# A change to a kernel

A Trainium2 kernel in raw Bass. Each change is traced through the code before it is run; then its result is given, and at the end why.

## The inputs

From the reference program:

~~~python
kernel_name = 'mk_conv_seq_d2_conv_nhwc64_r4_99efa2'
~~~

The reference program's inputs, by name, type and shape:

~~~text
x: float32 [4, 64, 64, 16]
L0_conv_g1: float32 [16]
L0_conv_b1: float32 [16]
L0_conv_g2: float32 [16]
L0_conv_b2: float32 [16]
L0_conv_w_te: float32 [16, 32]
L0_conv_b_te: float32 [32]
L0_conv_w_fc: float32 [64, 64]
L0_conv_b_fc: float32 [64]
L0_conv_w_tp: float32 [32, 16]
L0_conv_b_tp: float32 [16]
L0_conv_w_fe: float32 [16, 32]
L0_conv_b_fe: float32 [32]
L0_conv_w_dw: float32 [3, 3, 1, 32]
L0_conv_b_dw: float32 [32]
L0_conv_w_fp: float32 [32, 16]
L0_conv_b_fp: float32 [16]
L1_conv_w_hidden: float32 [16, 192]
L1_conv_w_qkv: float32 [3, 3, 192, 192]
L1_conv_w_out: float32 [64, 16]
L1_conv_ln1_scale: float32 [16]
L1_conv_ln1_bias: float32 [16]
L1_conv_ln2_scale: float32 [64]
L1_conv_ln2_bias: float32 [64]
~~~

## The kernel

This version passes the check below. Parts that the changes do not touch are left out, as marked.

~~~python
from contextlib import ExitStack
import numpy as np
import concourse.bass as bass
from concourse import mybir
F32, BF16 = mybir.dt.float32, mybir.dt.bfloat16
ACT = mybir.ActivationFunctionType
ALU = mybir.AluOpType
AX = mybir.AxisListType
P = 128
NB, S, C = 4, 64, 16
G2 = NB // 2
H0 = 32
U = S // 2 + 1
S2 = S + 2
HID = 192
CH = HID // 3
# ... lines 17 to 23 left out
UV = U * S
EPS0, EPS1 = 1e-3, 1e-6
NX = 4
NW = S // NX
WJ = NX + 2
KW = WJ * C + WJ
WARM = 7
FPN = 96
def columns(*sizes):
    at, place = 0, {}
    for name, n in sizes:
# ... lines 35 to 46 stand in the diff
                    ("bfe", H0), ("dw", 3 * NX * H0), ("wfp", FPN), ("wo", 2 * C), ("b_tp", C), ("b_fp", C), ("hid", 2 * H0))
def constants():
    first, more, taps = np.zeros((P, NFIRST)), np.zeros((P, NMORE)), np.zeros((C, NTAPC))
    def put(name, a):
        for place, k in ((FIRST, first), (MORE, more), (TAPC, taps)):
            if name in place:
                lo, hi = place[name]
                k[:a.shape[0], lo:hi] = a.reshape(a.shape[0], hi - lo)
# ... lines 55 to 72 stand in the diff
    sel = np.zeros((2, NB, 2, C, NB, C))
    for r in range(2):
        for b in range(NB):
            sel[r, b, r, :, b, :] = np.eye(C)
    put("selre", sel[0].reshape(P, S))
    put("selim", sel[1].reshape(P, S))
    put("nselim", -sel[1].reshape(P, S))
# ... lines 80 to 102 left out
    put("fq", np.tile(np.concatenate([fr, fi, fr, fi]).T, (2, 1)))
    put("fk", np.tile(np.concatenate([fr, fi, fi, fr]).T, (2, 1)))
    pair = (np.arange(32) >= len(slots))[:, None]
    put("inv4", np.concatenate([ir, np.where(pair, ii, -ir), np.where(pair, 0, ii), np.where(pair, 0, ii)]))
    put("rep", np.concatenate([np.tile(np.eye(C), (1, WJ)), np.zeros((C, WJ))], 1))
    put("onessel", np.concatenate([np.zeros((C, WJ * C)), np.ones((C, WJ))], 1))
    put("one1", np.concatenate([np.zeros((1, WJ * C)), np.ones((1, WJ))], 1))
    ones = np.zeros((WJ, NW, NB, S2))
    for j in range(WJ):
        for t in range(NW):
            if 0 <= NX * t - 1 + j < S:
                ones[j, t, :, 1:S + 1] = 1
    return [a.astype(np.float32) for a in (first, more, taps, ones.reshape(WJ, -1))]
def laid_out(i):
    w = np.zeros((P, NWTS), np.float32)
# ... lines 118 to 125 stand in the diff
        put("fc2", i["L0_conv_w_fc"][0:H0], at=2 * H0 * r)
    copies = {"g1": 8, "b_fc": 2, "b_dw": 4, "ln1_scale": 8, "ln1_bias": 8, "ln2_scale": 2, "ln2_bias": 2}
    for n, v in enumerate(VECS):
        a = i[("L1_conv_" if v.startswith("ln") else "L0_conv_") + v]
        put("vecs", np.tile(a, copies.get(v, 1))[:, None], at=n)
    for q in range(4):
        put("tp", i["L0_conv_w_tp"], H0 * q, C * (q % 2))
# ... lines 133 to 150 left out
def two_blocks(nc, x, weights, wqkv, first, more, taps, ones_rows, norm2, out):
    with ExitStack() as ctx:
        def sb(name, shape, dtype=F32):
            return ctx.enter_context(nc.sbuf_tensor(name, shape, dtype))
        def sem(name):
            return ctx.enter_context(nc.semaphore(name))
        psum = ctx.enter_context(nc.psum_tensor("psum", [P, 8 * 512], F32))
        bank = [psum[:, 512 * i:512 * i + 512] for i in range(8)]
        padded = nc.dram_tensor("padded", (SLOTS, C, NB, 8 * S2), F32, kind="Internal").ap()
        parts = nc.dram_tensor("parts", (NB, 8, 3, C, 8 * S2), BF16, kind="Internal").ap()
        kf, km, kt, wt = sb("kf", [P, NFIRST]), sb("km", [P, NMORE]), sb("kt", [C, NTAPC]), sb("wt", [P, NWTS])
        def const(name, rows=P):
            for place, k in ((FIRST, kf), (MORE, km), (TAPC, kt), (WTS, wt)):
                if name in place:
                    lo, hi = place[name]
                    return k[0:min(rows, k.shape[0]), lo:hi]
        def vec(name, rows=P):
            n = WTS["vecs"][0] + VECS.index(name)
            return wt[0:rows, n:n + 1]
        xt = sb("xt", [P, G2, S, C])
        x1 = sb("x1", [P, G2, S, C])
        x2 = sb("x2", [P, G2, S, C])
        xc = sb("xc", [P, G2, S, C])
        sq = sb("sq", [P, G2, S, C])
# ... lines 175 to 181 stand in the diff
        arena = sb("arena", [P, 4 * UW])
        sp = arena[:, 0:UV]
# ... lines 184 to 199 stand in the diff
        wq = sb("wq", [HID // 2, 2, TAPS, HID])
        wfold = x2[:, 0, :, :].rearrange("p x c -> p (x c)")[:, 0:2 * HID]
        w9 = sb("w9", [C, 2, HID])
        w9s = sb("w9s", [C, 3, HID], BF16)
        wc = sb("wc", [P, HID])
        wc9 = sb("wc9", [P, HID], BF16)
        tr9 = sb("tr9", [P, 2, 3, 10, S2], BF16)
# ... lines 207 to 214 left out
        kh, pr = spare[:, 0:1024], spare[:, 1024:2048]
        yt = spare[:, 2048:4096].rearrange("p (i e n) -> p i e n", i=4, e=2)
# ... lines 217 to 221 left out
        ot = xt
# ... lines 223 to 228 left out
        v_turned = kh.rearrange("p (i e n) -> p i e n", i=2, e=2)
        ld_x0 = [sem(f"ld_x0{h}") for h in range(2)]
        ld_x1, ld_first, ld_more, ld_taps, ld_w, ld_q, ld_ones = map(
            sem, "ld_x1 ld_first ld_more ld_taps ld_w ld_q ld_ones".split())
        ready0, zero9, tr_zero = sem("ready0"), sem("zero9"), sem("tr_zero")
        smix_done, te_mm, dw_w_mm, wc_mm, wfold_ready, w9_ready, w9_split, wc_ld = map(
            sem, "smix_done te_mm dw_w_mm wc_mm wfold_ready w9_ready w9_split wc_ld".split())
        fe_ready, mix_ready, wdw_ready, wo_ready = map(sem, "fe_ready mix_ready wdw_ready wo_ready".split())
# ... lines 237 to 243 stand in the diff
        dw_mm, gelu2, fp_mm, x2_done = sem("dw_mm"), sem("gelu2"), sem("fp_mm"), sem("x2_done")
        tr_mm, tr_ev = sem("tr_mm"), sem("tr_ev")
        st_dma = [sem(f"st_dma{b}") for b in range(NB)]
        st9_dma = [sem(f"st9_dma{b}") for b in range(NB)]
        part_act, part_dve = sem("part_act"), sem("part_dve")
        im_first, im_second = sem("im_first"), sem("im_second")
        im_ld = [[sem(f"im_ld{b2}{th}") for th in range(2)] for b2 in range(2)]
# ... lines 251 to 271 stand in the diff
            return bank[(0, 1, 2, 5, 6)[n]]
        def ht_bank(m):
            return bank[3 if m == 3 else 6]
        def w_evac(copy, j):
            g, t4 = divmod(j, 4)
            src = bank[t4][0:WJ * C, :].rearrange("p (t b y) -> p t b y", t=4, b=2)
            return copy(uw[0:WJ * C, 4 * t4:4 * t4 + 4, 2 * g:2 * g + 2, 1:S + 1], src)
# ... lines 279 to 296 left out
        def chunk_landed(engine, n):
            g, th, b2, _, _ = where(n)
            if n == 0:
                engine.wait_ge(im_first, 16 * FIRST_LOADS)
# ... lines 301 to 306 left out
        def gather_into(copy, dst, src, e, n):
            g, th, b2, p, yh = where(n)
# ... lines 309 to 317 left out
        def unit_cols(u):
            w, p = divmod(u, 2)
            x0 = 32 * (w % 2) + 16 * p
            return w // 2, slice(x0, x0 + 16)
# ... lines 322 to 338 left out
            return bank[6 if i == 13 else 7]
        def unit_bank(u):
            return bank[7 if u < 5 else (4, 5, 6)[u - 5]]
        def fin_of(u):
# ... lines 343 to 348 stand in the diff
        @block.sync
        def _(sp_):
            xin = x.rearrange("(g b) y x c -> g (b y) x c", g=G2)
            for h in range(2):
                sp_.dma_start(xt[:, 0, xs(h)], xin[0][:, xs(h), :]).then_inc(ld_x0[h], 16)
            sp_.dma_start(xt[:, 1], xin[1]).then_inc(ld_x1, 16)
            sp_.dma_start(wt[:, :], weights).then_inc(ld_w, 16)
            sp_.dma_start(km[:, :], more).then_inc(ld_more, 16)
            sp_.dma_start(wq[:, :, :, :].rearrange("p q t n -> p q (t n)"), wqkv).then_inc(ld_q, 16)
            sp_.dma_start(ln2[:, :, :].rearrange("p i c -> p (i c)"), norm2).then_inc(ld_n2, 16)
            sp_.wait_ge(wfold_ready, 1)
            for t in range(FULL):
# ... lines 361 to 363 left out
                sp_.dma_start(wc[row:row + C, :], wfold[32 * j:32 * j + C, HID * e:HID * e + HID]).then_inc(wc_ld, 16)
            sp_.wait_ge(w9_split, 1)
            for r, (_, part) in enumerate(SPLIT):
                sp_.dma_start(wc9[C * r:C * r + C, :], w9s[:, part, :]).then_inc(wc_ld, 16)
            sp_.wait_ge(m2_mm, 5)
            sp_.dma_start(uw[WJ * C:KW, :, :, :].rearrange("p t b y -> p (t b y)"), ones_rows).then_inc(ld_ones, 16)
            def store_padded(b):
                g, b2 = divmod(b, 2)
                sp_.wait_ge(tr_ev, 2 * (g + 1))
# ... lines 373 to 375 left out
            def store_parts(b):
                sp_.wait_ge(part_dve, parts_ready(b))
# ... lines 378 to 381 left out
            def load_taps(b, t0, t1, done):
                at, w = S2 * t0, S2 * (t1 - t0) - 2
                sp_.wait_ge(st_dma[b], 16 * PAD_STORES)
                slots = padded.rearrange("s c b n -> (s c) b n")
                for dy, (row, n) in enumerate(GROUPS):
                    dst = ui[row:row + n, 1 - b % 2].rearrange("p x t y -> p x (t y)")[:, :, at:at + w]
                    src = bass.AP(padded.tensor, slots[0:1, b, dy + at:dy + at + w].offset, [[NB * 8 * S2, n], [C * NB * 8 * S2, 8], [1, w]])
                    sp_.dma_start(dst, src).then_inc(done, 16)
            def load_last(b, t0, t1, done):
                at, w = S2 * t0, S2 * (t1 - t0) - 2
                sp_.wait_ge(st9_dma[b], 16 * PART_STORES)
                rows = parts[b].rearrange("s i c n -> (i c) s n")
                for row, n in GROUPS:
                    dst = ui9[row:row + n, 1 - b % 2].rearrange("p x t y -> p x (t y)")
                    sp_.dma_start(dst[:, :, at:at + w], rows[0:n, :, 2 + at:2 + at + w]).then_inc(done, 16)
            def load_tap():
                slots = padded.rearrange("s c b n -> (s c) b n")
                src = bass.AP(padded.tensor, slots[2 * C:2 * C + 1, 0, 2:2 * S2].offset, [[NB * 8 * S2, C], [C * NB * 8 * S2, 8], [1, 2 * S2 - 2]])
                sp_.wait_ge(w_mm, 8)
                sp_.dma_start(tap_rows.rearrange("p x t y -> p x (t y)")[:, :, 0:2 * S2 - 2], src).then_inc(im_first, 16)
# ... lines 402 to 411 left out
            sp_.wait_ge(fp_mm, 8)
# ... lines 413 to 420 left out
            for th in range(2):
                for b2 in range(2):
                    sp_.wait_ge(tiled, 8 * th + 4 * b2 + 4)
                    sp_.wait_ge(tiled9, 8 * th + 4 * b2 + 4)
                    load_chunk(1, th, b2)
            ov = out.rearrange("(g b) y x c -> g (b y) x c", g=G2)
            for u in range(8):
                g, cols = unit_cols(u)
                sp_.wait_ge(out_add, u + 1)
                sp_.dma_start(ov[g, :, cols, :], ot[:, g, cols, :]).then_inc(out_st, 16)
            sp_.wait_ge(out_st, 16 * 8)
        @block.gpsimd
        def _(pool):
            pool.memset(eps[:, 0:1], EPS0).then_inc(ready0, 1)
            pool.memset(eps[:, 1:2], EPS1).then_inc(ready0, 1)
            pool.memset(ht[:, U:U + 8, :], 0.0).then_inc(ready0, 1)
            pool.memset(zp[:, :, 0:S2:S2 - 1, :], 0.0).then_inc(zp_zero, 1)
# ... lines 438 to 445 stand in the diff
                return const(name).rearrange("p (a c) -> p a c", a=1).broadcast_to([P, S // 2, C])
            pool_links = [0]
            def pool_link(ins_):
                ins_.then_inc(pool_chain, 1)
                pool_links[0] += 1
                pool.wait_ge(pool_chain, pool_links[0])
            def split(left, a, part, signal):
                pool_link(pool.tensor_copy(part[0], a))
                pool_link(pool.tensor_tensor(left, a, part[0], ALU.subtract))
                pool_link(pool.tensor_copy(part[1], left))
                pool.tensor_tensor(part[2], left, part[1], ALU.subtract).then_inc(signal, 1)
            pool.wait_ge(w9_ready, 1)
            split(w9[:, 1, :], w9[:, 0, :], [w9s[:, i, :] for i in range(3)], w9_split)
            for g in range(G2):
                for h in range(2):
                    pool.wait_ge(centred, half_no(0, g, h))
                    pool.tensor_tensor(xt[:, g, xs(h)], xt[:, g, xs(h)], per_channel("b_tp"), ALU.add).then_inc(xb_done, 1)
            pool.wait_ge(m2_mm, 5)
            pool.memset(uw[0:WJ * C, :, :, 0:S2:S2 - 1], 0.0).then_inc(uw_zero, 1)
            for g in range(G2):
                for h in range(2):
                    pool.wait_ge(z_done, half_no(1, g, h))
                    pool.tensor_tensor(x1[:, g, xs(h)], x1[:, g, xs(h)], per_channel("b_fp"), ALU.add).then_inc(x1b_done, 1)
# ... lines 469 to 471 left out
            def gate(i):
# ... lines 473 to 476 left out
                pool.tensor_tensor(y, y, v_of(i), ALU.mult).then_inc(gated, 1)
# ... lines 478 to 480 left out
            pool.wait_ge(o_squared, 15)
            pool.tensor_tensor(groups(oc[:, 2]), groups(oc[:, 2]), v_of(14), ALU.mult).then_inc(weighed, 1)
            pool.wait_ge(qkv_ev, 32)
            for e in range(2):
# ... lines 485 to 490 stand in the diff
            act.dma_start(kt[:, :], taps).then_inc(ld_taps, 16)
            tables = []
            def load_table(func):
                act.activation(eps[:, 2 + len(tables):3 + len(tables)], eps[:, 0:1], func)
                tables.append(func)
            def square(k, g, halves=(0, 1)):
                for h in halves:
                    act.wait_ge(centred, half_no(k, g, h))
                    act.activation(sq[:, g, xs(h)], xc[:, g, xs(h)], ACT.Square).then_inc(squared, 1)
            def deviation(k, g, halves=(0, 1)):
                for h in halves:
                    act.wait_ge(var_sum, half_no(k, g, h))
                    act.activation(st[:, g, 2, xs(h)], st[:, g, 1, xs(h)], ACT.Sqrt, bias=eps[:, k // 2:k // 2 + 1],
                                   scale=1.0 / C).then_inc(sd_done, 1)
            def part(g, i, b2):
                if i == 0:
# ... lines 507 to 510 left out
                    act.copy(part_of(0, b2), tr[:, g, b2, 1:9, 1:S + 1]).then_inc(part_act, 1)
                else:
                    act.wait_ge(part_dve, 4 * g + b2 + 1)
                    act.copy(part_of(1, b2), left_of(g, b2)).then_inc(part_act, 1)
# ... lines 515 to 520 left out
            def gather9(n):
                chunk_landed(act, n)
                if n >= 2:
                    act.wait_ge(qkv_mm, n - 1)
                    gather_into(act.copy, tile9, ui9_pairs, 4, n).then_inc(tiled9, 1)
                else:
                    gather_tap(act.copy, n).then_inc(tiled9, 1)
            act.wait_ge(ready0, 2)
# ... lines 529 to 568 stand in the diff
                    square(1, 0, (0,))
                act.wait_ge(i1_mm, j + 1)
                act.copy(yy[:, j].rearrange("p q x -> p (q x)"), bank[j][:, :]).then_inc(i1_act, 1)
            deviation(1, 0, (0,))
            square(1, 0, (1,))
            deviation(1, 0, (1,))
            act.wait_ge(m2_mm, 5)
            for h in range(2):
                act.wait_ge(w_mm, h + 1)
                w_evac(act.copy, h).then_inc(w_act, 1)
                square(1, 1, (h,))
            deviation(1, 1)
            for j in (2, 3):
                act.wait_ge(w_mm, j + 1)
                w_evac(act.copy, j).then_inc(w_act, 1)
            load_table(ACT.Gelu)
            for g in range(G2):
                if g == 1:
                    load_table(ACT.Gelu)
                for j in range(4 * g, 4 * g + 4):
# ... lines 589 to 596 left out
                    act.activation(gd_of(j), bank[4 + j % 4][:, :].rearrange("p (t b y) -> p t b y", t=4, b=2),
                                   ACT.Gelu, bias=vec("b_dw")).then_inc(gelu2, 1)
# ... lines 599 to 673 left out
            turned(12)
            o_square_half(0)
            o_square_half(1)
            turned(13)
# ... lines 678 to 689 stand in the diff
        def _(dve):
            done = [0]
            def link(ins_):
                ins_.then_inc(chain, 1)
                done[0] += 1
                dve.wait_ge(chain, done[0])
# ... lines 696 to 700 left out
            def spread(g, h, src):
                dve.scalar_tensor_tensor(out=xc[:, g, xs(h)], in0=bc(st[:, g, 0, xs(h)]), scalar=-1.0 / C, in1=src[:, g, xs(h)],
                                         op0=ALU.mult, op1=ALU.add).then_inc(centred, 1)
            def variance(k, g, halves=(0, 1)):
                for h in halves:
                    dve.wait_ge(squared, half_no(k, g, h))
                    dve.tensor_reduce(out=st[:, g, 1, xs(h)], in_=sq[:, g, xs(h)], axis=AX.X, op=ALU.add).then_inc(var_sum, 1)
            def normalise(k, g, dst, halves=(0, 1)):
                for h in halves:
                    dve.wait_ge(sd_done, half_no(k, g, h))
                    link(dve.reciprocal(st[:, g, 3, xs(h)], st[:, g, 2, xs(h)]))
                    dve.tensor_tensor(dst[:, xs(h)], xc[:, g, xs(h)], bc(st[:, g, 3, xs(h)]), ALU.mult).then_inc(z_done, 1)
            def split(g, i, images=(0, 1)):
                dve.wait_ge(tr_mm, 2 * g + 2)
                for b2 in images:
                    dve.wait_ge(part_act, 4 * g + 2 * i + b2 + 1)
                    if i == 0:
                        dve.tensor_tensor(left_of(g, b2), tr[:, g, b2, 1:9, 1:S + 1], part_of(0, b2), ALU.subtract).then_inc(part_dve, 1)
                    else:
                        dve.tensor_tensor(part_of(2, b2), left_of(g, b2), part_of(1, b2), ALU.subtract).then_inc(part_dve, 1)
            def bordered(g):
                for i in range(2):
                    dve.wait_ge(tr_mm, 2 * g + i + 1)
                    dve.tensor_scalar(tr[:, g, :, 1 + 4 * i:5 + 4 * i, 1:S + 1], tr_bank(g, i)[:, :].rearrange("p (t b y) -> p b t y", t=4, b=2),
                                      vec("ln1_scale"), vec("ln1_bias"), ALU.mult, ALU.add).then_inc(tr_ev, 1)
# ... lines 726 to 734 left out
            dve.wait_ge(ld_x1, 16)
            centre(1, 0, xt)
            normalise(0, 0, planes(0).rearrange("p c x -> p x c"))
# ... lines 738 to 744 stand in the diff
                dve.wait_ge(f2_mm, n + 1)
                dve.tensor_copy(sp[:, spans(n)], f2_bank(n)[:, 0:spans(n).stop - spans(n).start]).then_inc(f2_ev, 1)
            for n in range(5):
                w = spans(n).stop - spans(n).start
                dve.wait_ge(m2_mm, n + 1)
                dve.tensor_copy(hc[:, spans(n)], bank[2][:, 0:w]).then_inc(m2_ev, 1)
                if n >= 1:
                    dve.wait_ge(ht_mm, n)
                    dve.tensor_copy(ht[:, 8 * n - 8:8 * n, :].rearrange("p u n -> p (u n)"), ht_bank(n - 1)[:, :]).then_inc(ht_ev, 1)
            dve.wait_ge(ht_mm, 5)
            dve.tensor_copy(ht[:, 32, :], ht_bank(4)[:, 0:S]).then_inc(ht_ev, 1)
# ... lines 756 to 758 left out
            dve.tensor_tensor(wdw[:, :, :, :].rearrange("p a b h -> p (a b) h"), const("dw", KW).rearrange("p (a h) -> p a h", h=H0),
                              bank[7][0:KW, 0:H0].rearrange("p (a h) -> p a h", a=1).broadcast_to([KW, 3 * NX, H0]), ALU.mult).then_inc(wdw_ready, 1)
            def x1_add(j):
                g, xh = divmod(j, 2)
                cols = slice(32 * xh, 32 * xh + 32)
                dve.wait_ge(i2_mm, j + 1)
                dve.tensor_tensor(x1[:, g, cols, :], x1_bank(j)[:, :].rearrange("p (c x) -> p x c", c=C),
                                  xt[:, g, cols, :], ALU.add).then_inc(x1_done, 1)
# ... lines 767 to 827 left out
            def o_sum(i):
                dve.wait_ge(o_mm, i + 1)
                dve.tensor_reduce(out=stat[:, i % 2, 0, :], in_=groups(o_bank(i)), axis=AX.X, op=ALU.add).then_inc(o_summed, 1)
            def o_centre(i):
                if i >= 3:
                    dve.wait_ge(yt_mm, i - 2)
                dve.wait_ge(o_summed, i + 1)
                dve.scalar_tensor_tensor(out=groups(oc[:, i % 3]), in0=per_group(stat[:, i % 2, 0, :]), scalar=-1.0 / CH, in1=groups(o_bank(i)),
                                         op0=ALU.mult, op1=ALU.add).then_inc(o_centred, 1)
            def o_centre_half(e):
                src, total = o_half(e).rearrange("p (t c) -> p t c", t=4), stat[:, 1, 0, 4 * e:4 * e + 4]
                dve.wait_ge(o_mm, 16 + e)
                dve.tensor_reduce(out=total, in_=src, axis=AX.X, op=ALU.add).then_inc(o_summed, 1)
                dve.wait_ge(yt_mm, 13)
# ... lines 842 to 844 left out
            def o_variance(i):
                dve.wait_ge(o_squared, i + 1 if i < 15 else 17)
                dve.tensor_reduce(out=stat[:, i % 2, 1, :], in_=groups(oq if i < 15 else oq_last), axis=AX.X, op=ALU.add).then_inc(o_var, 1)
            def o_scale(i):
                y, s = groups(oc[:, i % 3]), stat[:, i % 2]
                dve.wait_ge(o_sd, i + 1)
                link(dve.reciprocal(s[:, 3, :], s[:, 2, :]))
                dve.tensor_tensor(y, y, per_group(s[:, 3, :]), ALU.mult).then_inc(o_norm, 1)
            def o_scale_last(i, pieces):
                y, s = groups(oc[:, i % 3]), stat[:, i % 2]
                dve.wait_ge(o_sd, i + 1)
                link(dve.reciprocal(s[:, 3, :], s[:, 2, :]))
# ... lines 857 to 868 stand in the diff
                    o_centre(s - 2)
                    o_variance(s - 2)
                if s == 0:
# ... lines 872 to 894 left out
            o_centre_half(0)
            o_centre_half(1)
            o_variance(14)
# ... lines 898 to 907 stand in the diff
            mm = pe.matmul
            def keep_warm(times, a, free=6, cols=512):
                for _ in range(times):
                    mm(bank[free][:, 0:cols], a[:, 0:P], a[:, 0:cols], start=True, stop=True)
            pe.wait_ge(ready0, 3)
# ... lines 913 to 920 stand in the diff
                pe.wait_ge(fe_ready, 2)
                mm(bank[7][0:KW, 0:H0], const("rep", C), feg[:, :], start=True, stop=False)
                mm(bank[7][0:KW, 0:H0], brep[:, :], const("fe", C), start=False, stop=False)
                mm(bank[7][0:KW, 0:H0], const("one1", 1), const("bfe", 1), start=False, stop=True).then_inc(dw_w_mm, 1)
            def conv_weights():
                pe.wait_ge(ld_q, 16)
                hid = const("hid", HID // 2).rearrange("p (q n) -> p q n", q=2)
                for j in range(4):
                    for q in range(2):
                        mm(bank[6][32 * j:32 * j + 32, 0:2 * HID], hid[:, q, :], wq[:, q, 2 * j:2 * j + 2, :].rearrange("p t n -> p (t n)"),
                           start=(q == 0), stop=(q == 1))
                for q in range(2):
                    last = mm(bank[5][0:32, 0:HID], hid[:, q, :], wq[:, q, FULL, :], start=(q == 0), stop=(q == 1))
# ... lines 934 to 973 stand in the diff
                    mix_bias(3)
            def ht_step(m):
                pe.wait_ge(m2_ev, m + 1)
                if m == 0:
                    pe.wait_ge(gelu1, MIX_BANKS.index(6) + 1)
                elif m == 3:
                    pe.wait_ge(gelu1, 15)
                else:
                    pe.wait_ge(ht_ev, min(m, 3))
# ... lines 983 to 986 left out
                last.then_inc(ht_mm, 1)
            def mix2(n):
                w = spans(n).stop - spans(n).start
                pe.wait_ge(gelu1, NB * n + NB)
                if n >= 1:
                    pe.wait_ge(m2_ev, n)
# ... lines 993 to 1018 stand in the diff
                    ht_step(n - 2)
            mix2(4)
            ht_step(3)
            ht_step(4)
            pe.wait_ge(ht_ev, 5)
            pe.wait_ge(ready0, 3)
            def inverse_x(g):
                for j in range(2 * g, 2 * g + 2):
                    for c in range(8):
                        for b2 in range(2):
                            col = C * (2 * g + b2) + 8 * (j % 2) + c
                            for part in range(2):
                                at = 64 * b2 + 32 * part
# ... lines 1032 to 1034 left out
            def inverse_y(g):
                pe.wait_ge(i1_dve, 1)
                pe.wait_ge(i1_act, 1 + 2 * g)
                for j in range(2 * g, 2 * g + 2):
                    cols = slice(32 * (j % 2), 32 * (j % 2) + 32)
                    src = yy[:, 2 * g:2 * g + 2, :, cols].rearrange("p j q x -> p (j q) x")
                    mm(x1_bank(j)[:, :], const("e2"), src, start=True, stop=True).then_inc(i2_mm, 1)
# ... lines 1042 to 1124 left out
            def forward(i):
# ... lines 1126 to 1129 left out
                for part, name, signal in ((1, "fk", fk_mm), (0, "fq", f_mm)):
                    for q in range(2):
                        rows = slice(64 * q, 64 * q + 64)
                        src = qkv[i % 4][rows, :, :, CH * part:CH * part + CH].rearrange("p e t c -> p (e t) c")
                        last = mm(bank[2 + 2 * part + q][:, :], const(name)[rows], src, start=True, stop=True)
                    last.then_inc(signal, 1)
            def forward_half(e):
# ... lines 1137 to 1139 left out
                for part, name in enumerate(("fq", "fk")):
                    for q in range(2):
                        rows = slice(64 * q, 64 * q + 64)
# ... lines 1143 to 1158 left out
            def turn(i):
                if i == 0:
                    pe.wait_ge(tr_ev, 4)
                else:
# ... lines 1163 to 1165 left out
                    elif i < 12 and unit_after(i - 1) is not None:
                        pe.wait_ge(pj_ev, unit_after(i - 1) + 1)
# ... lines 1168 to 1170 left out
                last.then_inc(yt_mm, 1)
            def turn_v(i):
# ... lines 1173 to 1178 left out
                last.then_inc(vt_mm, 1)
            def turn_last(i, ts, to, n):
# ... lines 1181 to 1183 left out
                last.then_inc(last_mm, 1)
            def unit(u):
                p = u % 2
                pe.wait_ge(yt_ev, 4 * (u // 2) + p + 3)
                if 1 <= u < 5:
                    pe.wait_ge(pj_ev, u)
                for b2 in range(2):
                    for e in range(2):
                        q = 2 * b2 + e
                        last = mm(unit_bank(u)[32 * q:32 * q + 32, 0:256], const("wo"), yt[:, 2 * b2 + p, e, :], start=True, stop=True)
                last.then_inc(pj_mm, 1)
            def unit_first(u):
# ... lines 1196 to 1210 stand in the diff
                if s >= 1:
                    forward(s - 1)
                u = unit_after(s - 4)
# ... lines 1214 to 1226 left out
            inverse_half(0)
            turn(12)
            inverse_half(1)
            unit(5)
# ... lines 1231 to 1247 stand in the diff
        'L1_conv_ln1_bias', 'L1_conv_ln2_scale', 'L1_conv_ln2_bias']
def kernel(**inputs):
    import concourse.bacc as _bacc
    from concourse.bass_utils import run_bass_kernel_spmd as _run
# ... lines 1252 to 1254 left out
    first, more, taps, ones = constants()
# ... lines 1256 to 1261 left out
~~~

## The check

Each version is built for the chip and then run in the instruction-level simulator with its race detector on. The run must end, and the outputs must be finite and agree with the reference within bounds. A version can fail by a data race, a semaphore race, a deadlock, NaN or inf, wrong values, a read of memory that it has not written, or a refusal by the build. The simulator fills memory that was never written with NaN and refuses most reads of bytes that still belong to an earlier tile. The race detector takes semaphore waits and drains, with what follows from them, as order. Queue order serves between TensorE's matmuls and transposes, except in the row-tile case below; on another engine it does not order a compute instruction's write after an earlier compute instruction's read, whatever the distance. It also counts as data races, when nothing orders them, two engines on one PSUM bank and 32-partition quadrant, reads included; two matmuls from different row tiles of one tiling mode into one bank and quadrant; and two Pool instructions in which different Q7 cores both read or both write the same 16 partitions, the cores being counted from each operand's start partition. A wait on an engine's compute instruction covers its earlier compute instructions. Most reads of SBUF or PSUM bytes last written under another tensor's name are refused, padding included.

## Change 1, to the kernel above

~~~diff
--- before.py
+++ after.py
@@ -35,12 +35,13 @@
         place[name] = (at, at + n)
         at += n
     return place, at
-FIRST, NFIRST = columns(("f1c", 2 * U), ("f1s", 2 * U), ("mask", 2 * NB), ("sign", 1))
-MORE, NMORE = columns(("dre", S), ("dim", S), ("selre", S), ("selim", S), ("nselim", S), ("ev", 2 * S), ("e2", P), ("ident", P),
+FIRST, NFIRST = columns(("f1a", 4 * U), ("f1b", 4 * U), ("mask", 2), ("sign", 1))
+MORE, NMORE = columns(("dre", S), ("selre", S), ("selim", S), ("nselim", S), ("ev", 2 * S), ("e2", P), ("ident", P),
                       ("fq", P), ("fk", P), ("inv4", CH))
 TAPC, NTAPC = columns(("rep", KW), ("onessel", KW), ("one1", KW))
-QUADS = (0, 2, 1, 3)
 MIX_BANKS = (7, 3, 4, 0, 1, 5, 6, 7, 3, 4, 0, 1, 5, 7, 3, 4, 0, 1, 5, 7)
+F1_GROUPS = [(g, slice(c, min(c + n, C))) for g in range(G2) for c, n in ((0, 3), (3, 3), (6, 3), (9, 3), (12, 2), (14, 2))]
+F1_VECTOR, F1_SCALAR = (4, 5, 6, 8, 10), (0, 1, 2, 3, 7, 9, 11)
 SPLIT = [(d, w) for w in range(3) for d in range(3) if (d, w) != (2, 2)]
 VECS = "b_te b1 g1 b_fc g2 b2 b_dw ln1_scale ln1_bias ln2_scale ln2_bias".split()
 WTS, NWTS = columns(("teT", NB * C), ("te", H0), ("fc", 4 * H0), ("fc2", 4 * H0), ("vecs", len(VECS)), ("tp", 2 * C), ("fe", H0),
@@ -55,18 +56,14 @@
     n = np.arange(S)
     th = 2 * np.pi * np.outer(n, np.arange(U)) / S
     eye2 = np.eye(2)
-    put("f1c", np.einsum("ab,yu->aybu", eye2, np.cos(th)).reshape(P, 2 * U))
-    put("f1s", np.einsum("ab,yu->aybu", eye2, -np.sin(th)).reshape(P, 2 * U))
+    put("f1a", np.einsum("ab,ryu->aybru", eye2, [np.cos(th), -np.sin(th)]).reshape(P, 4 * U))
+    put("f1b", np.einsum("ab,ryu->aybru", eye2, [-np.sin(th), -np.cos(th)]).reshape(P, 4 * U))
     ph = 2 * np.pi * np.outer(n, n) / S
     co, si = np.cos(ph), np.sin(ph)
     put("dre", np.concatenate([co, si]))
-    put("dim", np.concatenate([-si, co]))
-    mask = np.zeros((2, NB, C, 2, NB))
-    for b in range(NB):
-        mask[:, b, :, 0, b] = 1
-        mask[0, b, :, 1, b] = 1
-        mask[1, b, :, 1, b] = -1
-    put("mask", mask.reshape(P, 2 * NB))
+    mask = np.ones((NB, 2, C, 2))
+    mask[:, 1, :, 1] = -1
+    put("mask", mask.reshape(P, 2))
     sign = np.ones((P, 1))
     sign[3 * H0:] = -1
     put("sign", sign)
@@ -118,8 +115,8 @@
     def put(name, a, row=0, at=0):
         lo = WTS[name][0] + at
         w[row:row + a.shape[0], lo:lo + a.shape[1]] = a
-    for b in range(NB):
-        put("teT", i["L0_conv_w_te"].T, at=C * b)
+    for r in range(2):
+        put("teT", i["L0_conv_w_te"].T, at=3 * C * r)
     put("te", i["L0_conv_w_te"])
     for r in range(2):
         put("fc", i["L0_conv_w_fc"][H0 * r:H0 * r + H0], at=2 * H0 * r)
@@ -175,7 +172,6 @@
         zp = sb("zp", [P, G2, S2, C])
         st = sb("st", [P, G2, 4, S])
         spec = sb("spec", [P, 2 * UV])
-        f1 = spec[:, 0:UV].rearrange("p (u b c) -> p u b c", u=U, b=NB)
         hc = spec[:, UV:2 * UV]
         tr = sb("tr", [P, G2, 2, 10, S2])
         UW = S * S2
@@ -184,16 +180,16 @@
         gl = arena[:, 2176:2176 + 4096].rearrange("p (i b n) -> p i b n", i=2, b=NB)
         ht = arena[:, 6272:6272 + 4096].rearrange("p (u n) -> p u n", u=S)
         yy = arena[:, 10368:10368 + 2048].rearrange("p (j q x) -> p j q x", j=4, q=8)
+        f1 = arena[:, 12416:12416 + 2 * UV].rearrange("p (u b r c) -> p u b r c", u=U, b=NB, r=2)
         uw = arena[:, 0:NW * NB * S2].rearrange("p (t b y) -> p t b y", t=NW, b=NB)
         gd = arena[:, 4224:4224 + NW * NB * S].rearrange("p (t b y) -> p t b y", t=NW, b=NB)
         ui = arena[:, :].rearrange("p (i z n) -> p i z n", i=2, z=2)[:, :, 0, :].rearrange("p i (x t y) -> p i x t y", x=8, t=8)
         ui9 = arena[:, 3 * UW:4 * UW].bitcast(BF16).rearrange("p (i x t y) -> p i x t y", i=2, x=8, t=8)
         ui9_pairs = arena[:, 3 * UW:4 * UW].rearrange("p (i x t y) -> p i x t y", i=2, x=8, t=8)
-        smix = sb("smix", [P, 2 * NB])
-        wmix1 = sb("wmix1", [P, NB, 2, 2 * H0])
+        smix = sb("smix", [P, 2])
+        wmix1 = sb("wmix1", [P, 2, 2 * H0])
         hb = sb("hb", [H0, 2])
         wmix2 = sb("wmix2", [P, 2 * C])
-        wo_scale, wo_bias = sb("wo_scale", [P, 2 * C]), sb("wo_bias", [P, 2 * C])
         feg = sb("feg", [C, H0])
         brep = sb("brep", [C, KW])
         wdw = sb("wdw", [KW, 3, NX, H0])
@@ -237,7 +233,7 @@
         chain, act_chain, pool_chain = sem("chain"), sem("act_chain"), sem("pool_chain")
         centred, squared, var_sum, sd_done, z_done = map(sem, "centred squared var_sum sd_done z_done".split())
         f1_mm, f1_dve, f1_act, f2_mm, f2_ev = map(sem, "f1_mm f1_dve f1_act f2_mm f2_ev".split())
-        m1_bias, m1_half, m1_mm, gelu1, m2_mm, m2_ev, ht_mm, ht_ev = map(sem, "m1_bias m1_half m1_mm gelu1 m2_mm m2_ev ht_mm ht_ev".split())
+        m1_bias, m1_mm, gelu1, m2_mm, m2_ev, ht_mm, ht_ev = map(sem, "m1_bias m1_mm gelu1 m2_mm m2_ev ht_mm ht_ev".split())
         i1_mm, i1_dve, i1_act, i2_mm, x1_done = map(sem, "i1_mm i1_dve i1_act i2_mm x1_done".split())
         xb_done, zp_zero, x1b_done, uw_zero = map(sem, "xb_done zp_zero x1b_done uw_zero".split())
         w_mm, w_act, w_dve = sem("w_mm"), sem("w_act"), sem("w_dve")
@@ -251,21 +247,22 @@
         tiled, qkv_mm, qkv_ev = sem("tiled"), sem("qkv_mm"), sem("qkv_ev")
         fk_mm, f_mm, k_ev, prod, o_mm = sem("fk_mm"), sem("f_mm"), sem("k_ev"), sem("prod"), sem("o_mm")
         o_summed, o_centred, o_squared, o_var, o_sd, o_norm, gated = map(sem, "o_summed o_centred o_squared o_var o_sd o_norm gated".split())
-        yt_mm, yt_ev, pj_mm, pj_ev, out_add, out_st = map(sem, "yt_mm yt_ev pj_mm pj_ev out_add out_st".split())
+        yt_mm, yt_ev, pj_mm, pj_ev, turned_out, out_add, out_st = map(sem, "yt_mm yt_ev pj_mm pj_ev turned_out out_add out_st".split())
         ld_n2, tiled9 = sem("ld_n2"), sem("tiled9")
         weighed, weighted = sem("weighed"), sem("weighted")
-        vt_mm, vt_ev, last_mm, last_act, last_dve = map(sem, "vt_mm vt_ev last_mm last_act last_dve".split())
+        vt_mm, vt_ev, last_mm, last_ev = map(sem, "vt_mm vt_ev last_mm last_ev".split())
         block = ctx.enter_context(nc.Block())
         def spans(n):
             return slice(512 * n, min(512 * n + 512, UV))
         def planes(g):
             return sq[:, g].rearrange("p x c -> p (x c)").rearrange("p (c x) -> p c x", c=C)
         def f1_bank(j):
-            return bank[(0, 1, 2, 3, 4, 0, 1, 2)[j]]
+            return bank[j % 5 if j < 6 else (j - 5) % 5]
         def f1_evac(copy, j):
-            g, c4 = divmod(j, 4)
-            src = f1_bank(j)[:, 0:4 * 2 * U].rearrange("p (c b u) -> p c b u", c=4, b=2)
-            return copy(f1[:, :, 2 * g:2 * g + 2, 4 * c4:4 * c4 + 4].rearrange("p u b c -> p c b u"), src)
+            g, cs = F1_GROUPS[j]
+            n = cs.stop - cs.start
+            src = f1_bank(j)[:, 0:4 * U * n].rearrange("p (c b u) -> p c b u", c=n, b=4)
+            return copy(f1[:, :, 2 * g:2 * g + 2, :, cs].rearrange("p u b r c -> p c (b r) u"), src)
         def mix_bank(n, turn):
             return bank[MIX_BANKS[NB * n + turn]]
         def f2_bank(n):
@@ -343,6 +340,10 @@
             return fin if u < 6 else fin_last[u - 6]
         def quarter(a, e):
             return a[:, 256 * e:256 * e + 256]
+        def add_residual(engine, u):
+            g, cols = unit_cols(u)
+            res = lambda a: a[:, g, cols, :].rearrange("p (h x) c -> p x h c", h=2)
+            engine.tensor_tensor(res(ot), fin_of(u)[:, 1].rearrange("p (x h c) -> p x h c", x=8, h=2), res(x2), ALU.add).then_inc(out_add, 1)
         def gd_of(j):
             g, t4 = divmod(j, 4)
             return gd[:, 4 * t4:4 * t4 + 4, 2 * g:2 * g + 2, :]
@@ -438,8 +439,6 @@
             pool.wait_ge(ld_first, 16)
             pool.wait_ge(ld_w, 16)
             pool.tensor_scalar(smix[:, :], const("mask"), vec("g1"), None, ALU.mult).then_inc(smix_done, 1)
-            for scaled, name in ((wo_scale, "ln2_scale"), (wo_bias, "ln2_bias")):
-                pool.tensor_scalar(scaled[:, :], const("wo"), vec(name), None, ALU.mult).then_inc(wo_ready, 1)
             pool.memset(tr[:, :, :, :, :], 0.0).then_inc(tr_zero, 1)
             pool.memset(tr9[:, :, :, :, :], 0.0).then_inc(zero9, 1)
             def per_channel(name):
@@ -485,6 +484,9 @@
                 y = groups(oc[:, 0])[:, 4 * e:4 * e + 4]
                 pool.wait_ge(o_squared, 16 + e)
                 pool.tensor_tensor(y, y, v_of(15)[:, 4 * e:4 * e + 4], ALU.mult).then_inc(weighed, 1)
+            for u in (5, 6):
+                pool.wait_ge(turned_out, u + 1)
+                add_residual(pool, u)
         @block.scalar
         def _(act):
             act.dma_start(kf[:, :], first).then_inc(ld_first, 16)
@@ -529,40 +531,36 @@
             load_table(ACT.Sqrt)
             square(0, 0)
             deviation(0, 0)
-            square(0, 1)
-            deviation(0, 1)
-            for j in (1, 3):
-                act.wait_ge(f1_mm, j + 1)
-                f1_evac(act.copy, j).then_inc(f1_act, 1)
             act.wait_ge(ld_w, 16)
             act.wait_ge(ld_taps, 16)
             act.activation(feg[:, :], const("fe", C), ACT.Copy, scale=vec("g2", C)).then_inc(fe_ready, 1)
             act.activation(brep[:, :], const("onessel", C), ACT.Copy, scale=vec("b2", C)).then_inc(fe_ready, 1)
             act.wait_ge(ld_first, 16)
             act.activation(wmix2[:, :], const("tp"), ACT.Copy, scale=const("sign")).then_inc(mix_ready, 1)
+            square(0, 1)
+            deviation(0, 1)
             act.wait_ge(smix_done, 1)
             act.wait_ge(te_mm, 1)
-            for b in range(NB):
-                for s in range(2):
-                    act.activation(wmix1[:, b, s, :], bank[7][:, 0:2 * H0], ACT.Copy,
-                                   scale=smix[:, NB * s + b:NB * s + b + 1]).then_inc(mix_ready, 1)
+            for s in range(2):
+                act.activation(wmix1[:, s, :], bank[7][:, 0:2 * H0], ACT.Copy, scale=smix[:, s:s + 1]).then_inc(mix_ready, 1)
             act.activation(hb[:, 0:1], bank[7][0:H0, 64:65], ACT.Identity, bias=vec("b_te", H0)).then_inc(act_chain, 1)
-            act.wait_ge(act_chain, 1)
-            act.activation(hb[:, 1:2], hb[:, 0:1], ACT.Copy, scale=float(S * S)).then_inc(mix_ready, 1)
-            for j in (5, 7):
+            for j in F1_SCALAR:
                 act.wait_ge(f1_mm, j + 1)
                 f1_evac(act.copy, j).then_inc(f1_act, 1)
+                if j == 0:
+                    act.wait_ge(act_chain, 1)
+                    act.activation(hb[:, 1:2], hb[:, 0:1], ACT.Copy, scale=float(S * S)).then_inc(mix_ready, 1)
             act.wait_ge(wc_mm, 1)
             act.copy(w9[:, 0, :], bank[5][0:C, 0:HID]).then_inc(w9_ready, 1)
             act.copy(wfold[:, :], bank[6][:, 0:2 * HID]).then_inc(wfold_ready, 1)
             load_table(ACT.Gelu)
             for n in range(5):
                 w = spans(n).stop - spans(n).start
-                for turn, b in enumerate(QUADS):
-                    act.wait_ge(m1_mm, NB * n + turn + 1)
+                for b in range(NB):
+                    act.wait_ge(m1_mm, NB * n + b + 1)
                     if n >= 2:
                         act.wait_ge(m2_mm, n - 1)
-                    act.activation(gl[:, n % 2, b, 0:w], mix_bank(n, turn)[:, 0:w], ACT.Gelu, bias=vec("b_fc")).then_inc(gelu1, 1)
+                    act.activation(gl[:, n % 2, b, 0:w], mix_bank(n, b)[:, 0:w], ACT.Gelu, bias=vec("b_fc")).then_inc(gelu1, 1)
             load_table(ACT.Sqrt)
             for j in (1, 2, 3):
                 if j == 2:
@@ -678,12 +676,8 @@
             root(14)
             root(15)
             act.wait_ge(vt_mm, 2)
-            act.copy(kh, psum[:, 0:1024]).then_inc(vt_ev, 1)
+            act.activation(kh, psum[:, 0:1024], ACT.Copy, scale=vec("ln2_bias")).then_inc(vt_ev, 1)
             unit_out(5)
-            act.wait_ge(last_mm, 1)
-            act.copy(yt[:, 2].rearrange("p e n -> p (e n)"), bank[7][:, :]).then_inc(last_act, 1)
-            act.wait_ge(last_mm, 3)
-            act.copy(yt[:, 3, 1, :], bank[3][:, 0:256]).then_inc(last_act, 1)
             unit_out(6)
             unit_out(7)
         @block.vector
@@ -738,7 +732,7 @@
             centre(1, 1, xt)
             variance(0, 1)
             normalise(0, 1, planes(1).rearrange("p c x -> p x c"))
-            for j in range(0, 8, 2):
+            for j in F1_VECTOR:
                 dve.wait_ge(f1_mm, j + 1)
                 f1_evac(dve.tensor_copy, j).then_inc(f1_dve, 1)
             for n in range(5):
@@ -857,12 +851,18 @@
                 for n, gs in enumerate(pieces):
                     dve.wait_ge(weighed, i - 13 + n)
                     dve.tensor_tensor(y[:, gs], y[:, gs], per_group(s[:, 3, :])[:, gs], ALU.mult).then_inc(weighted, 1)
+            def out_turn(u):
+                dve.wait_ge(pj_ev, u + 1)
+                dve.transpose(fin_of(u)[:, 1], fin_of(u)[:, 0]).then_inc(turned_out, 1)
             def finish(u):
-                g, cols = unit_cols(u)
-                res = lambda a: a[:, g, cols, :].rearrange("p (h x) c -> p x h c", h=2)
-                dve.wait_ge(pj_ev, u + 1)
-                link(dve.transpose(fin_of(u)[:, 1], fin_of(u)[:, 0]))
-                dve.tensor_tensor(res(ot), fin_of(u)[:, 1].rearrange("p (x h c) -> p x h c", x=8, h=2), res(x2), ALU.add).then_inc(out_add, 1)
+                out_turn(u)
+                dve.wait_ge(turned_out, u + 1)
+                add_residual(dve, u)
+            def turned_last(i, src, e, n):
+                dve.wait_ge(last_mm, n)
+                dve.wait_ge(vt_ev, 1)
+                dve.scalar_tensor_tensor(out=yt[:, i % 4, e, :], in0=src, scalar=vec("ln2_scale"), in1=v_turned[:, i - 14, e, :],
+                                         op0=ALU.mult, op1=ALU.add).then_inc(last_ev, 1)
             for s in range(16):
                 if s >= 2:
                     o_sum(s - 2)
@@ -898,10 +898,12 @@
             o_variance(15)
             o_scale_last(14, (slice(0, 8),))
             o_scale_last(15, (slice(0, 4), slice(4, 8)))
-            dve.wait_ge(last_mm, 2)
-            dve.tensor_copy(yt[:, 3, 0, :], bank[2][:, 0:256]).then_inc(last_dve, 1)
-            finish(5)
-            finish(6)
+            for e in range(2):
+                turned_last(14, bank[7][:, 256 * e:256 * e + 256], e, 1)
+            for e in range(2):
+                turned_last(15, bank[2 + e][:, 0:256], e, 2 + e)
+            out_turn(5)
+            out_turn(6)
             finish(7)
         @block.tensor
         def _(pe):
@@ -913,8 +915,10 @@
             keep_warm(WARM, ht[:, U:U + 8, :].rearrange("p u n -> p (u n)"))
             pe.wait_ge(ld_w, 16)
             fc = const("fc", H0).rearrange("h (r n) -> h r n", r=2)
-            for r in range(2):
-                mm(bank[7][64 * r:64 * r + 64, 0:2 * H0], const("teT", H0), fc[:, r, :], start=True, stop=True)
+            te_T = const("teT", H0)
+            for b in range(NB):
+                for r in range(2):
+                    mm(bank[7][H0 * b:H0 * b + H0, 0:2 * H0], te_T[:, H0 * r:H0 * r + H0], fc[:, r, :], start=(r == 0), stop=(r == 1))
             mm(bank[7][0:H0, 64:65], const("te", C), vec("b1", C), start=True, stop=True).then_inc(te_mm, 1)
             def depthwise_weights():
                 pe.wait_ge(ld_taps, 16)
@@ -934,40 +938,41 @@
                 last.then_inc(wc_mm, 1)
             keep_warm(1, ht[:, U:U + 8, :].rearrange("p u n -> p (u n)"))
             pe.wait_ge(ld_first, 16)
-            for j in range(8):
-                g, c4 = divmod(j, 4)
-                if j == 4:
+            for j, (g, cs) in enumerate(F1_GROUPS):
+                if j == 5:
+                    pe.wait_ge(f1_act, 1)
+                if j == 6:
                     conv_weights()
-                if j == 5:
-                    pe.wait_ge(f1_dve, 1)
-                if j == 6:
-                    pe.wait_ge(f1_act, 1)
-                if j == 7:
-                    pe.wait_ge(f1_dve, 2)
+                    pe.wait_ge(f1_act, 2)
+                if j in (7, 8):
+                    pe.wait_ge(f1_act, j - 4)
+                if j >= 9:
+                    pe.wait_ge(f1_dve, j - 8)
                 pe.wait_ge(z_done, half_no(0, g, 1))
-                for c in range(4):
-                    for r, name in enumerate(("f1c", "f1s")):
-                        last = mm(f1_bank(j)[64 * r:64 * r + 64, 2 * U * c:2 * U * (c + 1)], planes(g)[:, 4 * c4 + c, :], const(name),
-                                  start=True, stop=True)
+                for c in range(cs.start, cs.stop):
+                    for r, name in enumerate(("f1a", "f1b")):
+                        at = 4 * U * (c - cs.start)
+                        last = mm(f1_bank(j)[64 * r:64 * r + 64, at:at + 4 * U], planes(g)[:, c, :], const(name), start=True, stop=True)
                 last.then_inc(f1_mm, 1)
-            pe.wait_ge(mix_ready, 10)
-            def mix_bias(turn):
-                mm(mix_bank(0, turn)[:, 0:1], const("fc2", H0), hb[:, 1:2], start=True, stop=True).then_inc(m1_bias, 1)
-            pe.wait_ge(f1_act, 2)
-            pe.wait_ge(f1_dve, 3)
-            for turn in range(3):
-                mix_bias(turn)
+            pe.wait_ge(mix_ready, 4)
+            def mix_bias(b):
+                mm(mix_bank(0, b)[:, 0:1], const("fc2", H0), hb[:, 1:2], start=True, stop=True).then_inc(m1_bias, 1)
+            mix_bias(0)
+            pe.wait_ge(f1_dve, 4)
+            mix_bias(1)
+            pe.wait_ge(f1_act, 6)
+            mix_bias(2)
             pe.wait_ge(ld_more, 16)
-            pe.wait_ge(f1_act, 4)
-            pe.wait_ge(f1_dve, 4)
+            pe.wait_ge(f1_act, 7)
+            pe.wait_ge(f1_dve, 5)
             for n in range(5):
                 if n == 3:
                     pe.wait_ge(w9_ready, 1)
                     pe.wait_ge(wfold_ready, 1)
                 for u in range(8 * n, min(8 * n + 8, U)):
-                    for r, name in enumerate(("dre", "dim")):
-                        last = mm(f2_bank(n)[64 * r:64 * r + 64, S * (u % 8):S * (u % 8) + S],
-                                  f1[:, u].rearrange("p b c -> p (b c)"), const(name), start=True, stop=True)
+                    for g in range(G2):
+                        last = mm(f2_bank(n)[64 * g:64 * g + 64, S * (u % 8):S * (u % 8) + S],
+                                  f1[:, u, 2 * g:2 * g + 2].rearrange("p b r c -> p (b r c)"), const("dre"), start=True, stop=True)
                 last.then_inc(f2_mm, 1)
                 if n == 3:
                     pe.wait_ge(f2_ev, 1)
@@ -993,26 +998,19 @@
                 for b in range(NB):
                     last = mm(bank[2][H0 * b:H0 * b + H0, 0:w], wmix2[:, :], gl[:, n % 2, b, 0:w], start=True, stop=True)
                 last.then_inc(m2_mm, 1)
-            def mix1(n, again):
+            def mix1(n):
                 w = spans(n).stop - spans(n).start
-                for turn, b in enumerate(QUADS):
-                    r = turn // 2 if not again else 1 - turn // 2
-                    rows = slice(64 * r + 32 * (b // 2), 64 * r + 32 * (b // 2) + 32)
-                    at = NB * n + turn
-                    if MIX_BANKS[at] in MIX_BANKS[:at] and not again:
+                for b in range(NB):
+                    rows = slice(H0 * b, H0 * b + H0)
+                    at = NB * n + b
+                    if MIX_BANKS[at] in MIX_BANKS[:at]:
                         pe.wait_ge(gelu1, max(i for i in range(at) if MIX_BANKS[i] == MIX_BANKS[at]) + 1)
-                    last = mm(mix_bank(n, turn)[:, 0:w], wmix1[rows, b].rearrange("p s n -> p (s n)"), sp[rows, spans(n)],
-                              start=(n > 0 and not again), stop=again, skip_group_check=(n == 0))
-                    if again:
-                        last.then_inc(m1_mm, 1)
-                if not again:
-                    last.then_inc(m1_half, 1)
+                    mm(mix_bank(n, b)[:, 0:w], wmix1[rows].rearrange("p s n -> p (s n)"), sp[rows, spans(n)],
+                       start=(n > 0), stop=True, skip_group_check=(n == 0)).then_inc(m1_mm, 1)
             pe.wait_ge(m1_bias, NB)
             for n in range(5):
                 pe.wait_ge(f2_ev, 5 if n == 1 else n + 1)
-                mix1(n, False)
-                pe.wait_ge(m1_half, n + 1)
-                mix1(n, True)
+                mix1(n)
                 if n >= 1:
                     mix2(n - 1)
                 if n >= 2:
@@ -1196,15 +1194,10 @@
                 pe.wait_ge(yt_ev, 7 + u)
                 for e in range(2):
                     mm(unit_bank(u)[32 * e:32 * e + 32, 0:256], const("wo"), yt[:, u - 6, e, :], start=True, stop=True)
-            def unit_v(u):
+            def unit_last(u):
+                pe.wait_ge(last_ev, 2 * u - 10)
                 for e in range(2):
-                    mm(unit_bank(u)[64 + 32 * e:64 + 32 * e + 32, 0:256], wo_bias[:, :], v_turned[:, u - 6, e, :], start=True, stop=False)
-            def unit_last(u):
-                pe.wait_ge(last_act, u - 5)
-                if u == 7:
-                    pe.wait_ge(last_dve, 1)
-                for e in range(2):
-                    last = mm(unit_bank(u)[64 + 32 * e:64 + 32 * e + 32, 0:256], wo_scale[:, :], yt[:, u - 4, e, :], start=False, stop=True)
+                    last = mm(unit_bank(u)[64 + 32 * e:64 + 32 * e + 32, 0:256], const("wo"), yt[:, u - 4, e, :], start=True, stop=True)
                 last.then_inc(pj_mm, 1)
             for s in range(16):
                 conv(2 * s)
@@ -1231,17 +1224,12 @@
             turn(13)
             turn_v(14)
             turn_v(15)
-            unit_first(6)
-            unit_first(7)
-            pe.wait_ge(wo_ready, 2)
-            pe.wait_ge(vt_ev, 1)
-            unit_v(6)
-            unit_v(7)
             turn_last(14, (0, 1, 2, 3), bank[7], 1)
             turn_last(15, (0, 1), bank[2], 2)
             turn_last(15, (2, 3), bank[3], 3)
-            unit_last(6)
-            unit_last(7)
+            for u in (6, 7):
+                unit_first(u)
+                unit_last(u)
 _INS = ['x', 'L0_conv_g1', 'L0_conv_b1', 'L0_conv_g2', 'L0_conv_b2', 'L0_conv_w_te', 'L0_conv_b_te', 'L0_conv_w_fc',
         'L0_conv_b_fc', 'L0_conv_w_tp', 'L0_conv_b_tp', 'L0_conv_w_fe', 'L0_conv_b_fe', 'L0_conv_w_dw', 'L0_conv_b_dw',
         'L0_conv_w_fp', 'L0_conv_b_fp', 'L1_conv_w_hidden', 'L1_conv_w_qkv', 'L1_conv_w_out', 'L1_conv_ln1_scale',
~~~

### Trace

1. Hunks in order.
- Constants: "f1a"/"f1b" (4U columns), "mask" 2 wide; "dim" and QUADS go; F1_GROUPS, F1_VECTOR, F1_SCALAR arrive. teT is now two copies at columns 0 and 48.
- `f1` moves from `spec` to arena 12416 on; `smix`, `wmix1` shrink; `wo_scale`, `wo_bias`, `m1_half` go; `turned_out`, `last_ev` arrive.
- `f1_bank`, `f1_evac`: 12 groups. `add_residual` is new.
- Pool: loses the wo scaling, gains the residual adds of units 5 and 6.
- Scalar: reordered, fewer wmix1 writes, kh scaled by ln2_bias, no last copies.
- Vector: F1_VECTOR, `out_turn`, `finish`, `turned_last`.
- PE: te, f1, f2, mix1, tail order.

2. Does the moved `f1` fit and stay clear? UV = 33·64 = 2112, so it spans 12416 to 16640; the arena is 4·4224 = 16896 wide. sp ends at 2112, gl at 6272, ht at 10368, yy at 12416. `ui` and `ui9` overlap it, but the printed part and padded loads depend on `tr_mm`/`tr_ev`, all after the f2 matmuls in PE order. No overlap is live.

3. Fourier algebra. Rows 0-63 of a bank hold (Fr, Fi) for r = 0, 1; rows 64-127 hold (Fi, -Fr). Against dre = [cos; sin], r=0 gives Fr cos + Fi sin and r=1 gives Fi cos - Fr sin: the real and imaginary parts of F·exp(-i ph). f2 writes rows 64g + 32·b + 16r + c, so sp rows are (image, r, channel). For n=3 the bank use is 396 columns, below 512. In `f1_evac`, b stride 32 and r stride 16 merge, and three free dims remain. Values hold.

4. Weights. te_T[:, 0:32] is [te, 0] and te_T[:, 32:64] is [0, te], the rest of `w` being zeros. The two matmuls accumulate with start at r=0 into quadrant b of bank 7, giving rows 16r + c = te·fc_r. The mask negates r=1 at s=1, as the old one did. g1 has 8 copies of 16, matching row mod 16. `mix_ready` counts 1 (wmix2) + 2 (wmix1) + 1 (hb) = 4, which is what PE awaits.

5. f1 bank reuse. Banks for j = 0..11: 0,1,2,3,4,0,1,2,3,4,0,1. j=5 follows j=0, scalar's 1st: `f1_act` 1. j=6 follows j=1: 2. j=7 follows j=2: 3. j=8 follows j=3: 4. j=9 follows j=4, vector's 1st: `f1_dve` 1. j=10 follows j=5: 2. j=11 follows j=6: 3. The formulas j-4 and j-8 give exactly these. mix_bias(1) in bank 3 needs j=8, vector's 4th; mix_bias(2) in bank 4 needs j=9, scalar's 6th; both counts match. Then totals 7 and 5 precede f2.

6. Can the row tiles of mix1 collide? mix1 for image b is row tile 32b, while mix_bias is row tile 0 on the same bank. `pe.wait_ge(m1_bias, NB)` orders them. Reused banks wait `gelu1` of the last user, for example at=7 (bank 7) awaits 1. There is now one matmul per bank and trip, so dropping `m1_half` removes no needed order. With n=0, start=False adds at column 0 (bit set by the bias) and overwrites elsewhere, as the Trainium skill's PSUM page describes for `has_written`.

7. Startup circularity? Scalar evacuates j=0 only after square(0,1), deviation(0,1), `smix_done` and `te_mm`; vector's variance(0,1) and Pool's smix need no f1 result. j=5 on PE merely awaits that evacuation. No cycle.

8. PE tail. turn_last(14) into bank 7 formerly came after unit_first(7)'s `yt_ev` wait. Its own wait lines are left out. The data it turns come from o_scale_last, which waits `o_sd` 15, and root(14) follows turned(13) on the scalar engine, so any wait on that data covers the old bank readers. unit_first(7) in bank 6 still waits `yt_ev` 14.

9. turned_last. i=14 reads both halves of bank 7 at `last_mm` 1; i=15 reads banks 2 and 3 at 2 and 3. Output yt·scale + v·bias, then wo, equals the old wo_scale and wo_bias sum. One PSUM tensor input and one SBUF input is legal. `vt_ev` 1 orders kh. Writing yt[:, 3] follows unit(5)'s read, earlier on PE than `last_mm`. unit_last(6) and (7) await `last_ev` 2 and 4. All counts agree.

10. Residual adds: who increments `out_add` now? Vector runs finish for units 0 to 4 and 7; Pool runs `for u in (5, 6): pool.wait_ge(turned_out, u + 1); add_residual(pool, u)`. Reads of fin are covered: `turned_out` comes only from vector, in unit order. For the vector, `finish(7)` does out_turn(7), waits `turned_out` 8, then adds and increments `out_add`.

11. Is vector's unit 7 increment ordered after Pool's two? Vector's waits in `out_turn` and `finish` are `pj_ev` (scalar's unit_out) and `turned_out` (its own). None names a Pool signal raised after unit 5's add. unit 6 and 7 have separate `fin_last` buffers, and the printed PE tail awaits only `yt_ev` and `last_ev`. So nothing printed holds finish(7) behind Pool's adds.

12. The consumer: sync runs `sp_.wait_ge(out_add, u + 1)` then stores `ot[:, g, cols, :]`. After units 0 to 4 the value is 5. For u=5 it awaits 6. That sixth increment may come from Pool's unit 5 or from vector's unit 7. If vector's lands first, the store of unit 5 leaves before Pool wrote it. Likewise 7 for u=6 can be met by Pool's unit 5 and vector's unit 7. Typical timing has Pool first, but the detector goes by order, not by timing. Formerly all eight increments came from vector in program order, so the count identified the unit.

13. Weighing: the spectral rewrite, the bank schedule and the folded ln2 scaling hold. The fault is one semaphore raised by two unordered engines with waits at intermediate values. It also implies an unordered store against Pool's write, but the ambiguity of the wait is the root and the likelier first report. Forecast: semaphore race on `out_add`.

Verdict before the run: it fails with a semaphore race (chance of passing: 8 in 100).

### Result

The version failed with a semaphore race.

~~~text
SemaphoreRace: DVE (I-1564) increments semaphore 198:out_add from 7 to 8 and is not ordered after SP (I-214)'s wait for it >= 6, which can be met by Pool (I-351) (incremented it to 6) and also by this update: on hardware the wait may pass after either.
~~~

## Trying a fix

Steps 11 and 12 found it: DVE I-1564 is unit 7's add, Pool I-351 unit 5's, SP I-214 the wait for `out_add` >= 6. The repair orders unit 7's increment after Pool's two; in `finish` it leaves both adds on Pool and the transpose unheld.

~~~diff
--- before.py
+++ after.py
@@ -858,4 +858,6 @@
                 out_turn(u)
                 dve.wait_ge(turned_out, u + 1)
+                if u == 7:
+                    dve.wait_ge(out_add, 7)
                 add_residual(dve, u)
             def turned_last(i, src, e, n):
~~~

Five vector adds and Pool's two make 7, so the vector's unit 7 increment comes after both of Pool's, and each count names its unit again. No cycle arises: Pool needs only `turned_out` 6 and 7, raised before `finish(7)`. Sync stores unit 7 last anyway. The main risk is a second fault that the first hid, in the left-out waits of `unit_out` or `turn_last`, or in the values. Chance of passing: 84 in 100.

The patched version passed the check.

The run confirms that `dve.wait_ge(out_add, 7)` clears the race and that no second fault shows; the patched version was not run on a chip. The fault is gone, with more order than the data need: vector's unit 7 add no longer overlaps Pool's two adds, though it touches other columns. A separate semaphore for Pool would keep that overlap. The forecast's "Five vector adds" rests on left-out lines.

## Why change 1 failed

The rule, where every increment is 1 as here, is that an increment that a wait does not count must be ordered after the wait or after the increments that the wait counts. The message names vector's unit 7 increment as not ordered after sync's wait, and nothing printed orders it after Pool's sixth. In the earlier kernel vector's `finish` made the increments of `out_add` in one program order, so that each count named a unit.

A chip could be harmed: engines are ordered only through semaphores, so an early pass lets the store read `ot` before Pool writes unit 5. That bad order was not run.

The trace in hindsight. Steps 10 to 12 decided it, and they hold.

Step 8 rests partly on left-out lines, namely the waits of `turn_last` and which engine read bank 7 before it. Step 10's finish of units 0 to 4 stands in left-out lines too.

The order of the increments in the failing run agrees with step 12's remark that Pool usually comes first. The patched version leaves the spectral, bank and ln2 changes as they are, so those doubts close for the check. The unordered store that step 13 adds is the same fault's consequence, and the patched wait removes it.

To carry over. When part of a loop's work moves to a second engine, check every intermediate wait on the semaphore that both engines now raise. Where every increment is 1, unless each increment that a wait does not count comes after that wait or after the increments that it counts, the count no longer tells which unit finished.
